# A change to a kernel

A Trainium2 kernel in raw Bass. Each change is traced through the code before it is run; then its result is given, and at the end why.

## The inputs

The reference program's inputs, by name, type and shape:

~~~text
L0_attn_x: float32 [16, 256, 128]
L0_attn_W_in: float32 [128, 512]
L0_attn_conv_w: float32 [4, 1, 256]
L0_attn_conv_b: float32 [256]
L0_attn_W_x: float32 [256, 96]
L0_attn_W_dt: float32 [64, 256]
L0_attn_b_dt: float32 [256]
L0_attn_A_log: float32 [256, 16]
L0_attn_D: float32 [256]
L0_attn_W_out: float32 [256, 128]
L0_ffn_gate_w: float32 [128, 64]
L0_ffn_gate_b: float32 [64]
L0_ffn_w1: float32 [64, 128, 512]
L0_ffn_b1: float32 [64, 512]
L0_ffn_w2: float32 [64, 512, 128]
L0_ffn_b2: float32 [64, 128]
~~~

## The kernel

This version passes the check below. Parts that the changes do not touch are left out, as marked.

~~~python
import concourse.bass as bass
from concourse import mybir
from contextlib import ExitStack
FP = mybir.dt.float32
BF = mybir.dt.bfloat16
I32 = mybir.dt.int32
U32 = mybir.dt.uint32
ALU = mybir.AluOpType
ACT = mybir.ActivationFunctionType
P = 128
T = 4096
D = 128
NI = T // P
E = 64
CAP = 64
H = 512
HC = H // P
# ... lines 18 to 21 left out
BS, SEQ = 16, 256
C2 = 2
NS = 16
DTR = 64
KC = 4
CH = 512
NQ = T // CH
# ... lines 29 to 32 left out
NCG = C2 * P // CW
# ... lines 34 to 58 left out
                  zeroed=16 * K, x_psum=PAIRS, xt=PAIRS, h_psum=PAIRS, hs=PAIRS, ht_psum=PAIRS, hb=PAIRS,
                  hT=PAIRS, y_psum=PAIRS, yo=PAIRS, gdiag=K * NI // 4 * 3, sum=8, x=8, x4=K * 8)
def macaron(nc, x_in, W_in, conv_w, conv_b, W_x, W_dt, b_dt, A_log, D_w, W_out,
            gate_w, gate_b, w1, b1, w2, b2, out):
    ctx = ExitStack()
    with ctx:
        def sb(name, shape, dt=FP):
            return ctx.enter_context(nc.sbuf_tensor(name, shape, dt))
        xn_dram = [nc.dram_tensor(f"xn_dram{f}", [T, D], FP).ap() for f in range(2)]
        y_dram = [nc.dram_tensor(f"y_dram{f}", [K * T, D], FP).ap() for f in range(2)]
        c_dram = nc.dram_tensor("c_dram", [NQ, NS, CH], FP).ap()
        dt_dram = nc.dram_tensor("dt_dram", [NQ, C2 * P, CH], FP).ap()
        b2_dram = nc.dram_tensor("b2_dram", [3, E, D], BF).ap()
        X = sb("X", [P, NI, D])
        R1 = sb("R1", [P, 4096])
        R2 = sb("R2", [P, 4096])
        BIG = sb("BIG", [P, 32768])
        ident = sb("ident", [P, P])
        zeros = sb("zeros", [P, 128])
        gw = sb("gw", [P, E])
# ... lines 79 to 85 stand in the diff
        Wdt = sb("Wdt", [DTR + 1, C2 * P])
        Wout = sb("Wout", [P, C2, D])
        An4 = sb("An4", [P, NCG, GS])
        fold64 = sb("fold64", [P, 64])
        fold32 = sb("fold32", [P, CW])
        state_more = sb("state_more", [P, 2, C2 * CH])
        stack = sb("stack", [P, T], BF)
        st = sb("st", [P, NI, 6])
        mv = sb("mv", [P, NI, 2])
        rstd = sb("rstd", [P, NI])
        nmr = sb("nmr", [P, NI])
        gate = sb("gate", [P, NI, K])
        gsum = sb("gsum", [P, NI])
        low = sb("low", [P, K, NI], BF)
        high = sb("high", [P, 1])
        earlier = sb("earlier", [P, P], BF)
        ones = sb("ones", [P, P], BF)
        one = sb("one", [1, P])
        ixb = sb("ixb", [P, K, NI], BF)
        ci = sb("ci", [P, PAIRS], I32)
        si = sb("si", [P, PAIRS], I32)
        gtmp = sb("gtmp", [P, 1])
        tok_idx = sb("tok_idx", [P, PAIRS], I32)
        row_idx = sb("row_idx", [P, PAIRS], I32)
# ... lines 110 to 113 left out
        ix8 = small[:, 896:1152].bitcast(U32).rearrange("p (i k) -> p i k", k=8)
        b2_rows = small[0:E, 1440:1440 + D]
        b2_parts = small[0:E, 1568:1568 + 3 * D // 2].bitcast(BF).rearrange("e (w d) -> e w d", w=3)
        b2_rest = small[0:E, 1760:1760 + D]
        code_sb = small[:, 1152:1152 + CAP]
        rf = small[:, 1280:1280 + 5 * PAIRS].rearrange("p (m j) -> p m j", m=5)
        XN = R1[:, :].rearrange("p (i d) -> p i d", d=D)
        XT = R2[:, :]
        wbuf = [BIG[:, 2048 * s:2048 * s + 2048] for s in range(RING)]
        wbuf += [R1[:, 2048:4096], state_more[:, :, :].rearrange("p u n -> p (u n)")]
        w1s = [w[:, 0:1024].rearrange("p (a h) -> p a h", a=2) for w in wbuf]
        w2s = [w[:, 1024:2048].rearrange("p (a c d) -> p a c d", a=2, c=HC) for w in wbuf]
        B0 = 2048 * RING
        V = R2[:, 0:3072].bitcast(BF).rearrange("p (k e i) -> p k e i", k=K, i=NI)
        mask = R2[:, 3072:3328].bitcast(BF).rearrange("p (e q) -> p e q", q=NQ)
        running = R2[:, 3328:3840].rearrange("p (e q) -> p e q", q=NQ)
        marks = BIG[:, B0:B0 + 1024].bitcast(BF).rearrange("p (e i) -> p e i", i=NI)
        prefix = BIG[:, B0 + 1024:B0 + 2048].bitcast(BF).rearrange("p (e i) -> p e i", i=NI)
        W = BIG[:, B0 + 2048:B0 + 8192].bitcast(BF)\
# ... lines 133 to 139 stand in the diff
        hb = [BIG[:, B1 + 1024 + 512 * u:B1 + 1536 + 512 * u] for u in range(2)]
        hT = [BIG[:, B1 + 2048 + 512 * u:B1 + 2560 + 512 * u].rearrange("p (c n) -> p c n", c=HC)
              for u in range(2)]
        xt = [BIG[:, B1 + 3072 + 128 * u:B1 + 3200 + 128 * u] for u in range(2)]
        yo = [BIG[:, B1 + 3328 + 128 * s:B1 + 3456 + 128 * s] for s in range(RING)]
        b2s = [BIG[0:3, B1 + 4352 + 128 * s:B1 + 4480 + 128 * s].bitcast(BF).rearrange("w (a d) -> w a d", a=2)
               for s in range(RING)]
        B2 = B1 + 4352 + 128 * RING
        iotaE = BIG[:, B2:B2 + 1024].bitcast(BF).rearrange("p (e i) -> p e i", i=NI)
        place = [BIG[:, c:c + 1024].bitcast(BF).rearrange("p (n i) -> p n i", i=NI)
                 for c in (B0, B0 + 1024, B1 + 3072)]
        assert B2 + 1024 <= 32768
        xg = [R1[:, 128 * s:128 * s + 128] for s in range(RING)]
        gdiag = [R2[:, :], BIG[:, B0:B0 + 4096], BIG[:, B0 + 4096:B0 + 8192]]
        YK = BIG[:, 0:K * 4096].rearrange("p (k i d) -> p k i d", k=K, d=D)
        dA = BIG[:, 0:6144].rearrange("p (u b g t) -> p u b g t", u=6, b=2, g=2)
        state = [BIG[:, 6144 + 1024 * u:7168 + 1024 * u] for u in range(3)]
        prod = [BIG[:, 9216 + 1024 * u:10240 + 1024 * u].rearrange("p (b g t) -> p b g t", b=2, g=2) for u in range(RP)]
        dB = [BIG[:, 16384 + 4096 * u:20480 + 4096 * u].rearrange("p (k n s) -> p k n s", k=4, n=NS) for u in range(2)]
        HH = [BIG[:, 24576 + 1024 * u:25600 + 1024 * u].rearrange("p (h t) -> p h t", h=C2) for u in range(2)]
        SG = [BIG[:, 26624 + 1024 * u:27648 + 1024 * u].rearrange("p (h t) -> p h t", h=C2) for u in range(3)]
        dtR = [w.rearrange("p (b t) -> p b t", b=2) for w in
               [BIG[:, 29696 + 512 * u:30208 + 512 * u] for u in range(6)] + [R1[:, 512 * u:512 * u + 512] for u in range(2)]]
        XTp = [R1[:, 1024 + 520 * u:1024 + 520 * u + 2 * 259].rearrange("p (b t) -> p b t", b=2) for u in range(2)]
# ... lines 164 to 167 left out
        DT, DTU = [state_more[:, u, :].rearrange("p (h t) -> p h t", h=C2) for u in range(2)]
        dT = [small[:, 1024 * u:1024 * u + 1024].rearrange("p (k c) -> p k c", k=4) for u in range(2)]
        ps = ctx.enter_context(nc.psum_tensor("ps", [P, 8, 512], FP))
        L = ps[:, 0:4, :].rearrange("p g (k e) -> p (g k) e", e=E)
        G = Sems(ctx, nc, "g")
        M = Sems(ctx, nc, "m")
# ... lines 174 to 180 left out
        def ln_vector(e, S, before_stats=None):
# ... lines 182 to 197 left out
            step(nc.vector.tensor_scalar(v, mv[:, :, 1], EPS, None, ALU.add))
            step(nc.vector.tensor_single_scalar(z.bitcast(I32), v.bitcast(I32), 1, ALU.arith_shift_right))
            step(nc.vector.tensor_scalar(rstd[:, :].bitcast(I32), z.bitcast(I32), -1.0, float(0x5F3759DF),
                                         ALU.mult, ALU.add))
            for k in range(3):
                step(nc.vector.tensor_tensor(y, rstd[:, :], rstd[:, :], ALU.mult))
                step(nc.vector.scalar_tensor_tensor(out=z, in0=y, scalar=-0.5, in1=v, op0=ALU.mult, op1=ALU.mult))
                step(nc.vector.scalar_tensor_tensor(out=rstd[:, :], in0=z, scalar=1.5, in1=rstd[:, :],
                                                    op0=ALU.add, op1=ALU.mult))
            step(nc.vector.scalar_tensor_tensor(out=nmr[:, :], in0=mv[:, :, 0], scalar=-1.0, in1=rstd[:, :],
                                                op0=ALU.mult, op1=ALU.mult))
        def ln_normalise(e, S):
            for i in range(NI):
                if i % 4 < 3:
                    nc.vector.tensor_scalar(XN[:, i, :], X[:, i, :], mv[:, i, 0:1], rstd[:, i:i + 1],
                                            ALU.subtract, ALU.mult).then_inc(S("normed"), 1)
        def ln_scalar(e, S, ST):
            e.wait_ge(*ST.at("rstd", STAT_TOTALS["rstd"]))
            for i in range(3, NI, 4):
                nc.scalar.activation(XN[:, i, :], X[:, i, :], ACT.Identity, bias=nmr[:, i:i + 1],
                                     scale=rstd[:, i:i + 1]).then_inc(S("normed_act"), 1)
# ... lines 219 to 226 left out
        def ln_copy(e, S, g):
            e.wait_ge(*S.at("transposed", g + 1))
            src = ps[:, 4 + g % 4, :].rearrange("d (k p) -> d k p", k=4)
            dst = XT.rearrange("d (i p) -> d i p", i=NI)[:, 4 * g:4 * g + 4, :]
# ... lines 231 to 238 left out
        def moe_sync(e, S, f):
# ... lines 240 to 272 left out
            if f == 0:
                for k in range(K):
                    e.dma_start(y_dram[0][k * T:(k + 1) * T, :].rearrange("(p i) d -> p i d", p=P),
                                zeros[:, :].unsqueeze(1).broadcast_to([P, 32, 128])).then_inc(S("zeroed"), 16)
# ... lines 277 to 286 left out
        def moe_scalar(e, S, LS, f):
# ... lines 288 to 292 left out
            for k in range(K):
                e.wait_ge(*S.at("V", k + 1))
                nc.scalar.activation(W[:, k, 0], V[:, k], ACT.Copy, scale=high[:, 0:1]).then_inc(S("WH"), 1)
# ... lines 296 to 308 left out
            def gate_diagonals(j, s, r):
                if s % 4 == 3:
                    return
                for k in range(K):
                    nc.scalar.activation(gdiag[k][:, bass.ds(P * j, P)], ident[:, :], ACT.Copy,
                                         scale=gate[:, bass.ds(j, 1), k]).then_inc(S("gdiag"), 1)
# ... lines 315 to 332 left out
        def moe_tensor(e, S, LS, f):
            def logits(g):
                e.wait_ge(*LS.at("xT", 2 * g + 2))
                for k in range(8):
                    i = 8 * g + k
                    last = nc.tensor.matmul(ps[:, g, E * k:E * k + E], XT[:, i * P:i * P + P], gw[:, :],
# ... lines 339 to 342 left out
            else:
                e.wait_ge(M("x"), NQ)
            for g in range(4):
                nc.tensor.matmul(ps[:, g, :], one[:, :], gb[:, :].unsqueeze(1).broadcast_to([1, 8, E]),
# ... lines 347 to 437 left out
        def moe_vector(e, S, LS, f, before_stats=None):
# ... lines 439 to 449 left out
            nc.vector.tensor_tensor(gate[:, :, :], m8[:, :, 0:K], m8[:, :, 0:1].broadcast_to([P, NI, K]),
# ... lines 451 to 453 left out
            for k in range(K):
                nc.vector.tensor_tensor(V[:, k], iotaE, ixb[:, k, :].unsqueeze(1).broadcast_to([P, E, NI]),
                                        ALU.is_equal).then_inc(S("V"), 1)
            for k in range(1, K):
# ... lines 458 to 460 left out
                nc.vector.tensor_tensor(marks, V[:, 0] if k == 1 else marks, V[:, k], ALU.add)\
                    .then_inc(S("marks"), 1)
            nc.vector.tensor_tensor(W[:, 0, 1], V[:, 0], low[:, 0, :].unsqueeze(1).broadcast_to([P, E, NI]),
                                    ALU.mult).then_inc(S("WL"), 1)
            e.wait_ge(*S.at("before", 1))
            e.wait_ge(*S.at("mask", 2))
            nc.vector.tensor_tensor_scan(running.rearrange("p e q -> p (e q)"), mask.rearrange("p e q -> p (e q)"),
                                         ps[:, 7, :], 0.0, ALU.mult, ALU.add).then_inc(S("running"), 1)
# ... lines 469 to 471 left out
            nc.vector.tensor_tensor(prefix_j[:, 0], ps[:, 4, :].rearrange("p (e q) -> p e q", q=NQ), running,
                                    ALU.add).then_inc(S("prefix"), 1)
            for j in range(1, 4):
                e.wait_ge(*S.at("prefix", j))
                nc.vector.tensor_tensor(prefix_j[:, j], prefix_j[:, j - 1], marks_j[:, j - 1], ALU.add)\
                    .then_inc(S("prefix"), 1)
            e.wait_ge(*S.at("prefix", 4))
            nc.vector.tensor_tensor(picked, V, prefix.unsqueeze(1).broadcast_to([P, K, E, NI]), ALU.mult)\
                .then_inc(S("picked"), 1)
            half = E // 2
            for n in range(6):
                e.wait_ge(*S.at("picked", n + 1))
                nc.vector.tensor_tensor(picked[:, :, 0:half], picked[:, :, 0:half], picked[:, :, half:2 * half],
                                        ALU.add).then_inc(S("picked"), 1)
                half //= 2
            e.wait_ge(*S.at("picked", 7))
            for k in range(K):
                nc.vector.tensor_tensor(place[k], iotaE, picked[:, k, 0:1, :].broadcast_to([P, CAP, NI]),
# ... lines 490 to 495 left out
            nc.vector.scalar_tensor_tensor(out=gate[:, :, :], in0=gate[:, :, :], scalar=0.5,
                                           in1=gsum[:, :].unsqueeze(2).broadcast_to([P, NI, K]),
                                           op0=ALU.mult, op1=ALU.mult).then_inc(S("gs"), 1)
# ... lines 499 to 505 left out
            base, tok, k32, row, empty = [rf[:, m, :] for m in range(5)]
# ... lines 507 to 511 left out
            nc.vector.tensor_scalar(base, high_part, float(NI), float(-NI), ALU.mult, ALU.add).then_inc(S("decode"), 1)
            e.wait_ge(*S.at("decode", 3))
            nc.vector.tensor_tensor(tok, base, si[:, :], ALU.add).then_inc(S("decode"), 1)
# ... lines 515 to 517 left out
            nc.vector.tensor_scalar(empty, high_part, 0.0, float(2 * K * T), ALU.is_equal, ALU.mult)\
                .then_inc(S("decode"), 1)
            e.wait_ge(*S.at("decode", 5))
            nc.vector.scalar_tensor_tensor(out=row, in0=k32, scalar=float(T // NI), in1=tok,
                                           op0=ALU.mult, op1=ALU.add).then_inc(S("decode"), 1)
            e.wait_ge(*S.at("decode", 8))
            nc.vector.tensor_tensor(row_idx[:, :], row, empty, ALU.add).then_inc(S("decode"), 1)
# ... lines 525 to 531 left out
            def bias1(j, s, r):
# ... lines 533 to 535 left out
                bias = b1T[:, bass.ds(2 * HC * j, 2 * HC)].unsqueeze(2).broadcast_to([P, 2 * HC, CAP])
                nc.vector.tensor_tensor(hb[s % 2].rearrange("p (c n) -> p c n", n=CAP),
                                        ps[:, 3 + s % 2, :].rearrange("p (c n) -> p c n", n=CAP), bias,
                                        ALU.add).then_inc(S("hb"), 1)
# ... lines 540 to 548 left out
        def moe_residual(e, S, f, g):
            i = 4 * g + 3
            e.wait_ge(G(f"yk{PIECE[g]}"), 16 * K * (f + 1))
            for k in range(K):
                if k:
                    e.wait_ge(*S.at("x4", K * g + k))
                nc.vector.scalar_tensor_tensor(out=X[:, i, :], in0=YK[:, k, i, :], scalar=gate[:, i, k:k + 1],
                                               in1=X[:, i, :], op0=ALU.mult, op1=ALU.add).then_inc(S("x4"), 1)
                if k == 0:
                    e.wait_ge(*S.at("sum", g + 1))
                    t = X[:, 4 * g:4 * g + 3, :].rearrange("p i d -> p (i d)")
                    nc.vector.tensor_tensor(t, t, ps[:, g, 0:3 * D], ALU.add).then_inc(S("x"), 1)
# ... lines 561 to 568 left out
        def moe_pool(e, S, LS, f):
# ... lines 570 to 576 left out
            for k in range(1, K):
                e.wait_ge(*S.at("V", k + 1))
                nc.gpsimd.tensor_tensor(W[:, k, 1], V[:, k], low[:, k, :].unsqueeze(1).broadcast_to([P, E, NI]),
                                        ALU.mult).then_inc(S("WL_pool"), 1)
# ... lines 581 to 604 left out
        def wait(e, name, value):
            if value > 0:
                e.wait_ge(M(name), value)
        def place_of(n):
            return n // 8, n // 4 % 2, n % 4
        def mamba_sync(e):
            for b in range(NQ):
                wait(e, "bc", b + 1)
                e.dma_start(c_dram[b], bc[NS:2 * NS, :]).then_inc(M("c_stored"), 16)
                wait(e, "c_stored", 16 * (b + 1))
                wait(e, "prod", STEPS * (b - 1))
                e.dma_start(Cf[b % 2].rearrange("p g b t -> p (g b t)"),
                            c_dram[b].rearrange("(s g) t -> s (g t)", s=SLOTS).unsqueeze(1)
                            .broadcast_to([SLOTS, CW, GS * CH])).then_inc(M("c_loaded"), 16)
                for h in range(C2):
                    wait(e, "dt", 2 * b + h + 1)
                    e.dma_start(dt_dram[b, h * P:h * P + P, :], DT[:, h, :]).then_inc(M("dt_stored"), 16)
                wait(e, "dt_stored", 32 * (b + 1))
                for cg in range(NCG):
                    wait(e, "dA", STEPS * (b - 1) + 8 * (cg // 4) + 4 + cg % 4 + 1)
                    e.dma_start(dtR[cg].rearrange("p b t -> p (b t)"),
                                dt_dram[b, CW * cg:CW * cg + CW, :].unsqueeze(0)
                                .broadcast_to([SLOTS, CW, CH])).then_inc(M(f"dtr{cg // 4}"), 16)
        def mamba_tensor(e):
            def transposes(f):
                wait(e, "xn", f + 1)
                wait(e, "dtuT", 2 * f - 2)
# ... lines 632 to 651 stand in the diff
                nc.tensor.matmul(ps[:, 6 + h, :], Wg[:, h * P:h * P + P], XTp[b % 2][:, :, KC - 1:KC - 1 + SEQ],
                                 start=True, stop=True).then_inc(M("gate_psum"), 1)
            def x_proj(b):
                wait(e, "gate", 2 * b + 2)
                wait(e, "h", b + 1)
                for h in range(C2):
                    last = nc.tensor.matmul(ps[0:DTR + 2 * NS, 7, :], Wx[:, h, :], HH[b % 2][:, h, :],
                                            start=(h == 0), stop=(h == C2 - 1))
                last.then_inc(M("x_psum"), 1)
            def block_of(row, k):
                return row.rearrange("p (m k) -> p k m", k=4)[:, k]
            def b_transposes(b):
                wait(e, "bc", b + 1)
                wait(e, "y", 2 * b - 2)
                for k in range(4):
                    last = nc.tensor.transpose(ps[:, 5, NS * k:NS * k + NS], block_of(bc[0:NS, :], k),
                                               ident[DTR:DTR + NS, DTR:DTR + NS])
                last.then_inc(M("bt_psum"), 1)
            def dt_proj(b, h):
# ... lines 671 to 673 left out
            def dtu_transposes(b, m):
# ... lines 675 to 679 left out
                for k in range(2):
                    for h in range(C2):
                        last = nc.tensor.transpose(ps[:, 7, C2 * P * k + P * h:C2 * P * k + P * h + P],
                                                   block_of(DTU[:, h, :], 2 * m + k), ident[:, :])
                last.then_inc(M("dtuT_psum"), 1)
            def dbu(st):
                q, n = divmod(st, STEPS)
                h, gp, j = place_of(n)
                c0 = P * h + CW * j
                wait(e, "scanned", st - 1)
                if n == 0:
                    wait(e, "diag", 4 * q + 4)
                    wait(e, "dtuT", 2 * q + 2)
                for k in range(4):
                    for b in range(2):
                        for slot in range(SLOTS):
                            n0 = GS * slot + 2 * gp
                            last = nc.tensor.matmul(
                                ps[CW * slot:CW * slot + CW, 2 * (st % 2) + b, :]
                                .rearrange("p (g s k) -> p k g s", g=2, k=4)[:, k],
                                dT[q % 2][64 * b:64 * b + 64, k, c0:c0 + CW],
                                dB[q % 2][64 * b:64 * b + 64, k, n0:n0 + 2, :], start=True, stop=True)
# ... lines 702 to 708 stand in the diff
                    wait(e, "y", 2 * q)
                wait(e, "h", q + 1)
                nc.tensor.matmul(ps[:, 4 + h, :], diagD[:, h, :], HH[q % 2][:, h, :], start=True, stop=False)\
                    .then_inc(M("skip"), 1)
            def sum_states(q, h, gp, g):
                st = STEPS * q + 8 * h + 4 * gp
                wait(e, "prod", st + 4)
                for j in range(SLOTS):
                    last = nc.tensor.matmul(ps[CW * j:CW * j + CW, 4 + h, :], fold32[:, :], prod[(st + j) % RP][:, :, g, :],
                                            start=False, stop=(gp == 1 and g == 1))
                if g == 1:
                    last.then_inc(M("summed"), 1)
            def out_proj(q, j0, j1):
                if j0 == 0:
                    wait(e, "y", 2 * q + 2)
                    wait(e, "dt", min(2 * NQ, 2 * q + 5))
                    wait(e, "dtuT", min(2 * NQ, 2 * q + 4))
                    wait(e, "x", q)
                for j in range(j0, j1):
                    for h in range(C2):
                        last = nc.tensor.matmul(ps[:, 7, P * j:P * j + P],
                                                SG[q % 3][:, h, :].rearrange("p (t j) -> p j t", j=4)[:, j],
                                                Wout[:, h, :], start=(h == 0), stop=(h == C2 - 1))
                if j1 == 4:
                    last.then_inc(M("o_psum"), 1)
            e.wait_ge(M("pads"), 4)
            e.wait_ge(M("diagD"), C2)
            for q in range(-2, NQ + 1):
                b, f = q + 1, q + 2
                run, prev, back, front = 0 <= q < NQ, q >= 1, 0 <= b < NQ, f < NQ
                for n in range(STEPS):
                    if 0 <= STEPS * q + n + 2 < STEPS * NQ:
                        dbu(STEPS * q + n + 2)
                    if n == 0:
                        if prev:
                            sum_states(q - 1, 1, 1, 0)
                        if front:
                            transposes(f)
                    if n == 1:
                        if prev:
                            sum_states(q - 1, 1, 1, 1)
                        if back:
                            gates(b, 0)
                    if n == 2 and back:
                        gates(b, 1)
                    if n == 3 and run:
                        skip(q, 0)
                    if n == 4 and run:
                        sum_states(q, 0, 0, 0)
                    if n == 5:
                        if run:
                            sum_states(q, 0, 0, 1)
                        if back:
                            x_proj(b)
                    if n == 6 and back:
                        b_transposes(b)
                    if n == 7 and back:
                        dt_proj(b, 0)
                        dt_proj(b, 1)
                    if n == 8 and run:
                        sum_states(q, 0, 1, 0)
                    if n == 9:
                        if run:
                            sum_states(q, 0, 1, 1)
                        if prev:
                            out_proj(q - 1, 0, 2)
                    if n == 10:
# ... lines 776 to 805 stand in the diff
                for j in range(4):
                    i = 4 * q + j
                    last = nc.scalar.activation(XNc[:, j, :], X[:, i, :], ACT.Identity, bias=nmr[:, i:i + 1],
                                                scale=rstd[:, i:i + 1])
                last.then_inc(M("xn"), 1)
            def xt_copy(f):
                wait(e, "t_psum", f + 1)
                wait(e, "gate_psum", 2 * f - 2)
                for bb in range(2):
                    last = nc.scalar.activation(XTp[f % 2][:, bb, KC - 1:].rearrange("d (p j) -> d j p", j=4),
                                                ps[:, 7, :].rearrange("d (j b p) -> d b j p", j=4, b=2)[:, bb],
                                                ACT.Copy)
                last.then_inc(M("XT"), 1)
# ... lines 819 to 833 stand in the diff
                    nc.scalar.activation(SG[q % 3], SG[q % 3], ACT.Silu).then_inc(M("sg"), 1)
                nc.scalar.preload_act_table_set("natural_log_exp_and_others")
            def x_parts(b):
                wait(e, "x_psum", b + 1)
                wait(e, "dt_psum", 2 * b)
                nc.scalar.activation(ts[0:DTR, :], ps[0:DTR, 7, :], ACT.Copy)
                wait(e, "bt_psum", b)
                wait(e, "c_stored", 16 * b)
                nc.scalar.activation(bc, ps[DTR:DTR + 2 * NS, 7, :], ACT.Copy).then_inc(M("bc"), 1)
            def softplus_rest(b, h):
                m = 2 * b + h + 1
                wait(e, "dt_psum", m)
                wait(e, "dtuT_psum", 2 * b)
                z = DTU[:, h, :]
                nc.scalar.activation(z, ps[:, 7 - h, :], ACT.Abs).then_inc(M("soft"), 1)
                wait(e, "soft", 3 * m - 2)
                nc.scalar.activation(z, z, ACT.Exp, scale=-1.0).then_inc(M("soft"), 1)
                wait(e, "soft", 3 * m - 1)
                nc.scalar.activation(z, z, ACT.Ln, bias=1.0).then_inc(M("soft"), 1)
            def dtu_copy(b, m):
                wait(e, "dtuT_psum", 2 * b + m + 1)
                nc.scalar.activation(dT[b % 2][:, 2 * m:2 * m + 2], ps[:, 7, :].rearrange("p (k c) -> p k c", k=2),
                                     ACT.Copy).then_inc(M("dtuT"), 1)
            def decays(st):
                q, n = divmod(st, STEPS)
                h, gp, j = place_of(n)
                cg = SLOTS * h + j
                if gp == 0 and j == 0:
                    e.wait_ge(M(f"dtr{h}"), 64 * (q + 1))
                wait(e, "scanned", st - 5)
                for g in range(2):
                    last = nc.scalar.activation(dA[:, st % 6, :, g, 1:SEQ], dtR[cg][:, :, 1:SEQ], ACT.Exp,
                                                scale=An4[:, cg, 2 * gp + g:2 * gp + g + 1])
                last.then_inc(M("dA"), 1)
            e.wait_ge(*LST[1].at("rstd", STAT_TOTALS["rstd"]))
            e.wait_ge(M("pads"), 4)
            normalise(0)
            for q in range(-2, NQ):
                b, f = q + 1, q + 2
                run, back, front = 0 <= q < NQ, 0 <= b < NQ, f < NQ
# ... lines 874 to 881 stand in the diff
                        if run or back:
                            silus(q, b, run, back)
                    if n == 3 and back:
                        gate_copy(b, 0)
                        gate_copy(b, 1)
                    if n == 6 and back:
                        x_parts(b)
                    if n == 8 and back:
                        softplus_rest(b, 0)
                    if n == 9 and back:
                        softplus_rest(b, 1)
                    if n == 10 and q + 3 < NQ:
                        normalise(q + 3)
                    if n == 12 and back:
# ... lines 896 to 903 stand in the diff
                nc.vector.memset(XTp[u][:, :, 0:KC - 1], 0.0).then_inc(M("pads"), 1)
            nc.vector.memset(ts[DTR:DTR + 1, :], 1.0).then_inc(M("pads"), 1)
            nc.vector.memset(dA[:, :, :, :, 0:1].rearrange("p u b g t -> p (u b g) t"), 0.0).then_inc(M("pads"), 1)
            def diagonal(b, k):
                wait(e, "bt_psum", b + 1)
# ... lines 909 to 914 stand in the diff
                nc.vector.scalar_tensor_tensor(out=DT[:, h, :], in0=ps[:, 7 - h, :], scalar=0.0, in1=DTU[:, h, :],
                                               op0=ALU.max, op1=ALU.add).then_inc(M("dt"), 1)
            def y_out(q, h):
                wait(e, "summed", 4 * q + 2 * h + 2)
                wait(e, "sg", q + 1)
                nc.vector.tensor_tensor(SG[q % 3][:, h, :], ps[:, 4 + h, :], SG[q % 3][:, h, :], ALU.mult)\
                    .then_inc(M("y"), 1)
            def scan(st):
                wait(e, "dA", st + 1)
                wait(e, "dbu", st + 1)
                wait(e, "prod", st - 2)
                u = 2 * (st % 2)
                nc.vector.tensor_tensor_scan(state[st % 3], dA[:, st % 6].rearrange("p b g t -> p (b g t)"),
# ... lines 928 to 934 stand in the diff
                    if run:
                        scan(STEPS * q + n)
                    if n == 2 and prev:
                        y_out(q - 1, 1)
                    if 7 <= n <= 10 and back:
                        diagonal(b, n - 7)
                    if n == 8 and back:
                        dt(b, 0)
                    if n == 10 and back:
                        dt(b, 1)
                    if n == 11:
                        if run:
# ... lines 947 to 952 stand in the diff
            nc.vector.tensor_tensor(t, t, ps[:, 7, :], ALU.add).then_inc(M("x"), 1)
        def mamba_residual_ahead(e, i):
            if i == NI - 4:
                mamba_residual(e, NQ - 1)
            if i % 4 == 0:
                e.wait_ge(M("x"), i // 4 + 1)
        def mamba_pool(e):
            def times_c(st):
                q, n = divmod(st, STEPS)
                gp = place_of(n)[1]
                wait(e, "scanned", st + 1)
                if n == 0:
                    wait(e, "c_loaded", 16 * (q + 1))
                if st >= RP:
                    wait(e, "summed", (st - RP) // 4 + 1)
                nc.gpsimd.tensor_tensor(prod[st % RP], state[st % 3].rearrange("p (b g t) -> p b g t", b=2, g=2),
                                        Cf[q % 2][:, 2 * gp:2 * gp + 2].rearrange("p g b t -> p b g t"), ALU.mult)\
                    .then_inc(M("prod"), 1)
            def dtu(b, h):
                wait(e, "dt", 2 * b + h + 1)
                wait(e, "h", b + 1)
                nc.gpsimd.tensor_tensor(DTU[:, h, :], DT[:, h, :], HH[b % 2][:, h, :], ALU.mult)\
                    .then_inc(M("dtu"), 1)
            for q in range(-1, NQ):
                for n in range(STEPS):
                    if q >= 0:
                        times_c(STEPS * q + n)
                    if q + 1 < NQ and n == 9:
                        dtu(q + 1, 0)
                    if q + 1 < NQ and n == 11:
                        dtu(q + 1, 1)
        block = ctx.enter_context(nc.Block())
        @block.sync
        def _(e):
            xv = x_in.rearrange("(q b) (r j) d -> q (b r) (j d)", b=2, j=4)
            for q in range(NQ):
                e.dma_start(X[:, 4 * q:4 * q + 4, :].rearrange("p j d -> p (j d)"), xv[q]).then_inc(G(f"x{q // 2}"), 16)
            e.dma_start(gw[:, :], gate_w).then_inc(G("gwb"), 16)
            e.dma_start(gb[:, :], gate_b.rearrange("(a n) -> a n", a=1)).then_inc(G("gwb"), 16)
            e.dma_start(rows, b1).then_inc(G("rows"), 16)
            e.dma_start(b2_rows, b2).then_inc(G("b2"), 16)
# ... lines 994 to 1004 stand in the diff
            e.dma_start(Wout[:, :, :], W_out.rearrange("(h p) n -> p h n", p=P)).then_inc(G("mw"), 16)
            e.wait_ge(G("zero"), 3)
            moe_sync(e, F[0], 0)
            for k in range(K):
                e.dma_start(y_dram[1][k * T:(k + 1) * T, :].rearrange("(p i) d -> p i d", p=P),
                            zeros[:, :].unsqueeze(1).broadcast_to([P, 32, 128])).then_inc(M("zeroed"), 16)
            mamba_sync(e)
            e.wait_ge(M("o_psum"), NQ)
            moe_sync(e, F[1], 1)
            for i0, i1 in OUT_PIECES:
                e.wait_ge(*F[1].at("x", i1 // 4))
                e.wait_ge(*F[1].at("x4", K * i1 // 4))
                ov = out.rearrange("(q b) (r j) d -> q (b r) (j d)", b=2, j=4)
                for q in range(i0 // 4, i1 // 4):
                    e.dma_start(ov[q], X[:, 4 * q:4 * q + 4, :].rearrange("p j d -> p (j d)")).then_inc(G("out"), 16)
            e.wait_ge(G("out"), 16 * NQ)
        @block.gpsimd
        def _(e):
            def expert_numbers():
                nc.gpsimd.iota(iotaE, pattern=[[1, E], [0, NI]], base=0, channel_multiplier=0,
                               allow_small_or_imprecise_dtypes=True).then_inc(G("code"), 1)
            nc.gpsimd.memset(vrow, 0.0).then_inc(G("zero"), 1)
# ... lines 1027 to 1035 left out
                           allow_small_or_imprecise_dtypes=True).then_inc(G("code"), 1)
            nc.gpsimd.memset(earlier[:, :], -1.0).then_inc(G("ones"), 1)
            nc.gpsimd.memset(ones[:, :], 1.0).then_inc(G("ones"), 1)
            nc.gpsimd.memset(one[:, :], 1.0).then_inc(G("ones"), 1)
            e.wait_ge(G("ones"), 3)
            nc.gpsimd.affine_select(out=earlier[:, :], in_=earlier[:, :], compare_op=ALU.is_gt, fill=0.0, base=1,
                                    pattern=[[-1, P]], channel_multiplier=1).then_inc(G("code"), 1)
            e.wait_ge(G("ident"), 1)
            nc.gpsimd.tensor_tensor(fold64[:, :], ident[:, 0:64], ident[:, 64:128], ALU.add).then_inc(G("fold"), 1)
            e.wait_ge(G("fold"), 1)
            nc.gpsimd.tensor_tensor(fold32[:, :], fold64[:, 0:CW], fold64[:, CW:2 * CW], ALU.add)\
                .then_inc(G("fold"), 1)
            e.wait_ge(G("b2"), 16)
            nc.gpsimd.tensor_copy(b2_parts[:, 0, :], b2_rows).then_inc(G("b2_split"), 1)
            e.wait_ge(G("b2_split"), 1)
            nc.gpsimd.tensor_tensor(b2_rest, b2_rows, b2_parts[:, 0, :], ALU.subtract).then_inc(G("b2_split"), 1)
            e.wait_ge(G("b2_split"), 2)
            nc.gpsimd.tensor_copy(b2_parts[:, 1, :], b2_rest).then_inc(G("b2_split"), 1)
            e.wait_ge(G("b2_split"), 3)
            nc.gpsimd.tensor_tensor(b2_parts[:, 2, :], b2_rest, b2_parts[:, 1, :], ALU.subtract)\
# ... lines 1056 to 1064 stand in the diff
            expert_numbers()
            moe_pool(e, F[1], LNS[1], 1)
            for s in range(RING):
                e.wait_ge(G(f"scattered{s}"), 2 * 16 * ROUNDS)
        @block.scalar
        def _(e):
            for c in range(HC):
                e.wait_ge(G("biasT"), c + 1)
                nc.scalar.activation(b1T[:, :].rearrange("p (j c a) -> p c a j", a=2, c=HC)[:, c],
                                     ps[:, 4 + c, 0:E].rearrange("p (a j) -> p a j", a=2), ACT.Copy)\
                    .then_inc(G("bias"), 1)
            for h in range(C2):
                e.wait_ge(G("vT"), h + 1)
                nc.scalar.activation(vcol[:, h, :], ps[:, 2 + h, 0:8], ACT.Copy).then_inc(G("vcol"), 1)
            e.wait_ge(G("An4"), 1)
            nc.scalar.activation(An4[:, :, :], ps[:, 1, 0:NCG * GS].rearrange("p (n g) -> p n g", g=GS), ACT.Exp)\
                .then_inc(G("A"), 1)
            e.wait_ge(G("A"), 1)
            nc.scalar.activation(An4[:, :, :], An4[:, :, :], ACT.Copy, scale=-1.0).then_inc(G("A"), 1)
            for h in range(C2):
                e.wait_ge(G("vcol"), h + 1)
                nc.scalar.activation(diagD[:, h, :], ident[:, :], ACT.Copy, scale=vcol[:, h, 1:2])\
                    .then_inc(M("diagD"), 1)
            moe_scalar(e, F[0], LNS[0], 0)
            e.wait_ge(G("A"), 2)
            mamba_scalar(e)
            moe_scalar(e, F[1], LNS[1], 1)
        @block.vector
        def _(e):
            moe_vector(e, F[0], LNS[0], 0, lambda i: e.wait_ge(G(f"x{i // 8}"), 32) if i % 8 == 0 else None)
            mamba_vector(e)
            moe_vector(e, F[1], LNS[1], 1, lambda i: mamba_residual_ahead(e, i))
            for g in range(8):
                moe_residual(e, F[1], 1, g)
        @block.tensor
        def _(e):
            e.wait_ge(G("ident"), 1)
            e.wait_ge(G("rows"), 16)
# ... lines 1103 to 1109 stand in the diff
            for h in range(C2):
                for j in range(SLOTS):
                    for slot in range(SLOTS):
                        cg = SLOTS * h + j
                        last = nc.tensor.matmul(ps[CW * slot:CW * slot + CW, 1, GS * cg:GS * cg + GS],
                                                ident[:, CW * j:CW * j + CW], An[:, h, GS * slot:GS * slot + GS],
                                                start=True, stop=True)
            last.then_inc(G("An4"), 1)
            e.wait_ge(G("vcol"), C2)
            e.wait_ge(G("A"), 1)
            e.wait_ge(G("bias"), HC)
            e.wait_ge(G("gwb"), 32)
            moe_tensor(e, F[0], LNS[0], 0)
            mamba_tensor(e)
            moe_tensor(e, F[1], LNS[1], 1)
_INS = ['L0_attn_x', 'L0_attn_W_in', 'L0_attn_conv_w', 'L0_attn_conv_b', 'L0_attn_W_x', 'L0_attn_W_dt',
        'L0_attn_b_dt', 'L0_attn_A_log', 'L0_attn_D', 'L0_attn_W_out', 'L0_ffn_gate_w', 'L0_ffn_gate_b',
        'L0_ffn_w1', 'L0_ffn_b1', 'L0_ffn_w2', 'L0_ffn_b2']
_OUTS = [((BS, SEQ, D), 'float32')]
def kernel(**inputs):
# ... lines 1130 to 1144 left out
~~~

## The check

Each version is built for the chip and then run in the instruction-level simulator with its race detector on. The run must end, and the outputs must be finite and agree with the reference within bounds. A version can fail by a data race, a semaphore race, a deadlock, NaN or inf, wrong values, a read of memory that it has not written, or a refusal by the build. The simulator fills memory that was never written with NaN and refuses most reads of bytes that still belong to an earlier tile.

## Change 1, to the kernel above

~~~diff
--- before.py
+++ after.py
@@ -79,7 +79,7 @@
         gb = sb("gb", [1, E])
         b1T = sb("b1T", [P, PAIRS * HC * 2])
         Wg = sb("Wg", [P, C2 * P])
-        Wk = sb("Wk", [P, KC, C2 * P])
+        Wr = sb("Wr", [P, C2 * P])
         vcol = sb("vcol", [P, C2, 8])
         Wx = sb("Wx", [P, C2, DTR + 2 * NS])
         diagD = sb("diagD", [P, C2, P])
@@ -133,7 +133,6 @@
             .rearrange("p (k w e i) -> p k w e i", k=K, w=2, i=NI)
         B1 = B0 + 8192
         vrow = BIG[0:8, B1:B1 + C2 * P]
-        Wraw = BIG[:, B1 + 256:B1 + 256 + C2 * P]
         An = BIG[:, B1 + 512:B1 + 512 + C2 * NS].rearrange("p (h n) -> p h n", h=C2)
         picked = BIG[:, B1:B1 + 3072].bitcast(BF).rearrange("p (k e i) -> p k e i", k=K, i=NI)
         hs = [BIG[:, B1 + 512 * u:B1 + 512 * u + 512] for u in range(2)]
@@ -632,20 +631,17 @@
                 for j in range(4):
                     last = nc.tensor.transpose(ps[:, 7, j * P:j * P + P], XNc[:, j, :], ident[:, :])
                 last.then_inc(M("t_psum"), 1)
-            def raw(f, h, k0, k1):
-                if k0 == 0 and h == 0:
-                    wait(e, "XT", f + 1)
+            def raw(f, h):
+                wait(e, "XT", f + 1)
+                if h == 0:
                     wait(e, "dt", 2 * f)
-                if k0 == 0 and h == 1:
+                else:
                     wait(e, "y", 2 * f - 3)
-                for k in range(k0, k1):
-                    last = nc.tensor.matmul(ps[:, 6 - 2 * h, :], Wk[:, k, h * P:h * P + P], XTp[f % 2][:, :, k:k + SEQ],
-                                            start=(k == 0), stop=(k == KC - 1))
-                if k1 == KC:
-                    last.then_inc(M("raw_psum"), 1)
+                nc.tensor.matmul(ps[:, 6 - 2 * h, :], Wr[:, h * P:h * P + P], XTp[f % 2][:, :, KC - 1:KC - 1 + SEQ],
+                                 start=True, stop=True).then_inc(M("raw_psum"), 1)
             def gates(b, h):
                 if h == 0:
-                    wait(e, "raw", 2 * b + 1)
+                    wait(e, "tap", 6 * b + 5)
                 else:
                     wait(e, "XT", min(NQ, b + 2))
                     wait(e, "dtuT", 2 * b)
@@ -702,7 +698,7 @@
                 last.then_inc(M("dbu"), 1)
             def skip(q, h):
                 if h == 0:
-                    wait(e, "raw", min(2 * NQ, 2 * q + 4))
+                    wait(e, "tap", min(6 * NQ, 6 * q + 12))
                     wait(e, "y", 2 * q - 1)
                 else:
                     wait(e, "diag", min(4 * NQ, 4 * q + 8))
@@ -776,30 +772,22 @@
                         if prev:
                             out_proj(q - 1, 2, 4)
                         if front:
-                            raw(f, 0, 0, 1)
+                            raw(f, 0)
                     if n == 11:
                         if run:
                             skip(q, 1)
-                        if front:
-                            raw(f, 0, 1, 2)
                     if n == 12:
                         if run:
                             sum_states(q, 1, 0, 0)
                         if back:
                             dtu_transposes(b, 0)
-                        if front:
-                            raw(f, 0, 2, 3)
                     if n == 13:
                         if run:
                             sum_states(q, 1, 0, 1)
                         if back:
                             dtu_transposes(b, 1)
                         if front:
-                            raw(f, 0, 3, 4)
-                    if n == 14 and front:
-                        raw(f, 1, 0, 2)
-                    if n == 15 and front:
-                        raw(f, 1, 2, 4)
+                            raw(f, 1)
         def mamba_scalar(e):
             def normalise(q):
                 wait(e, "t_psum", q)
@@ -819,15 +807,15 @@
             def raw_copy(f, h):
                 wait(e, "raw_psum", 2 * f + h + 1)
                 wait(e, "skip", 2 * f - 2)
-                nc.scalar.activation(HH[f % 2][:, h, :], ps[:, 6 - 2 * h, :], ACT.Identity, bias=vcol[:, h, 0:1])\
-                    .then_inc(M("raw"), 1)
+                nc.scalar.activation(HH[f % 2][:, h, :], ps[:, 6 - 2 * h, :], ACT.Identity, bias=vcol[:, h, 0:1],
+                                     scale=vcol[:, h, 1 + KC:2 + KC]).then_inc(M("raw"), 1)
             def gate_copy(b, h):
                 wait(e, "gate_psum", 2 * b + h + 1)
                 wait(e, "o_psum", b - 2)
                 nc.scalar.activation(SG[b % 3][:, h, :], ps[:, 6 + h, :], ACT.Copy).then_inc(M("gate"), 1)
             def silus(q, b, run, back):
                 if back:
-                    wait(e, "raw", 2 * b + 2)
+                    wait(e, "tap", 6 * b + 6)
                     nc.scalar.activation(HH[b % 2], HH[b % 2], ACT.Silu).then_inc(M("h"), 1)
                 if run:
                     wait(e, "gate", 2 * q + 2)
@@ -874,8 +862,6 @@
                 for n in range(STEPS):
                     if 0 <= STEPS * q + n + 4 < STEPS * NQ:
                         decays(STEPS * q + n + 4)
-                    if n == 0 and back:
-                        raw_copy(b, 1)
                     if n == 1:
                         if front:
                             xt_copy(f)
@@ -896,8 +882,10 @@
                         dtu_copy(b, 0)
                     if n == 13 and back:
                         dtu_copy(b, 1)
+                    if n == 11 and front:
+                        raw_copy(f, 0)
                     if n == 14 and front:
-                        raw_copy(f, 0)
+                        raw_copy(f, 1)
         def mamba_vector(e):
             ln_vector(e, LST[1], lambda i: moe_residual_ahead(e, F[0], i))
             for u in range(2):
@@ -909,6 +897,16 @@
                 nc.vector.tensor_tensor(dB[b % 2][:, k], fold64[:, :].unsqueeze(1).broadcast_to([P, NS, 64]),
                                         ps[:, 5, NS * k:NS * k + NS].unsqueeze(2).broadcast_to([P, NS, 64]), ALU.mult)\
                     .then_inc(M("diag"), 1)
+            def tap(f, k):
+                back = KC - 1 - k
+                for h in range(C2):
+                    wait(e, "raw", 2 * f + h + 1)
+                    if k:
+                        wait(e, "tap", 6 * f + 2 * (k - 1) + h + 1)
+                    o = HH[f % 2][:, h, :].rearrange("p (b t) -> p b t", b=2)[:, :, back:]
+                    row = ps[:, 6 - 2 * h, :].rearrange("p (b t) -> p b t", b=2)[:, :, 0:SEQ - back]
+                    nc.vector.scalar_tensor_tensor(out=o, in0=row, scalar=vcol[:, h, 2 + k:3 + k], in1=o,
+                                                   op0=ALU.mult, op1=ALU.add).then_inc(M("tap"), 1)
             def dt(b, h):
                 wait(e, "soft", 3 * (2 * b + h + 1))
                 wait(e, "dt_stored", 32 * b)
@@ -928,7 +926,7 @@
                                              ps[:, u:u + 2, :].rearrange("p b n -> p (b n)"), 0.0, ALU.mult, ALU.add)\
                     .then_inc(M("scanned"), 1)
             wait(e, "pads", 4)
-            for q in range(-1, NQ + 1):
+            for q in range(-2, NQ + 1):
                 b = q + 1
                 run, prev, back = 0 <= q < NQ, q >= 1, 0 <= b < NQ
                 for n in range(STEPS):
@@ -947,6 +945,9 @@
                             y_out(q, 0)
                         if prev and run:
                             mamba_residual(e, q - 1)
+                    if n == 15 and q + 2 < NQ:
+                        for k in range(KC - 1):
+                            tap(q + 2, k)
         def mamba_residual(e, q):
             e.wait_ge(M("o_psum"), q + 1)
             t = X[:, 4 * q:4 * q + 4, :].rearrange("p i d -> p (i d)")
@@ -994,11 +995,10 @@
             e.wait_ge(G("zero"), 1)
             for k, v in enumerate((conv_b, D_w)):
                 e.dma_start(vrow[k:k + 1, :], v.rearrange("(a c) -> a c", a=1)).then_inc(G("vr"), 16)
+            e.dma_start(vrow[2:2 + KC, :], conv_w.rearrange("k o c -> k (o c)")).then_inc(G("vr"), 16)
             e.dma_start(An[:, :, :], A_log.rearrange("(h p) n -> p h n", p=P)).then_inc(G("vr"), 16)
-            e.dma_start(Wraw, W_in[:, 0:C2 * P]).then_inc(G("mw"), 16)
+            e.dma_start(Wr[:, :], W_in[:, 0:C2 * P]).then_inc(G("mw"), 16)
             e.dma_start(Wg[:, :], W_in[:, C2 * P:2 * C2 * P]).then_inc(G("mw"), 16)
-            e.dma_start(Wk[:, :, :].rearrange("p k c -> p (k c)"),
-                        conv_w.rearrange("k o c -> o (k c)").broadcast_to([P, KC * C2 * P])).then_inc(G("mw"), 16)
             e.dma_start(Wx[:, :, :], W_x.rearrange("(h p) n -> p h n", p=P)).then_inc(G("mw"), 16)
             e.dma_start(Wdt[0:DTR, :], W_dt).then_inc(G("mw"), 16)
             e.dma_start(Wdt[DTR:DTR + 1, :], b_dt.rearrange("(a c) -> a c", a=1)).then_inc(G("mw"), 16)
@@ -1056,9 +1056,6 @@
                 .then_inc(G("b2_split"), 1)
             e.wait_ge(G("b2_split"), 4)
             e.dma_start(b2_dram.rearrange("w e d -> e w d"), b2_parts).then_inc(G("b2_stored"), 16)
-            e.wait_ge(G("mw"), 16 * 7)
-            nc.gpsimd.tensor_tensor(Wk[:, :, :], Wk[:, :, :], Wraw.unsqueeze(1).broadcast_to([P, KC, C2 * P]),
-                                    ALU.mult).then_inc(G("Wk"), 1)
             moe_pool(e, F[0], LNS[0], 0)
             mamba_pool(e)
             e.wait_ge(M("o_psum"), NQ)
@@ -1103,7 +1100,7 @@
             for c in range(HC):
                 nc.tensor.transpose(ps[:, 4 + c, 0:E], rows.rearrange("e (p c) -> e c p", c=HC)[:, c, :],
                                     ident[0:E, 0:E]).then_inc(G("biasT"), 1)
-            e.wait_ge(G("vr"), 16 * 3)
+            e.wait_ge(G("vr"), 16 * 4)
             for h in range(C2):
                 nc.tensor.transpose(ps[:, 2 + h, 0:8], vrow[:, h * P:(h + 1) * P], ident[0:8, 0:8])\
                     .then_inc(G("vT"), 1)
~~~

### Trace

1. Hunks, in order.
- `Wk` [P, 4, 256] becomes `Wr` [P, 256]; `Wraw` in BIG at B1+256 goes.
- `raw(f, h)`: one matmul into bank 6 (h=0) or bank 4 (h=1); `gates` and `skip` wait on the new semaphore `tap`.
- Tensor schedule: raw(f,0) at n=10, raw(f,1) at n=13.
- `raw_copy` gains a scale from column 5 of `vcol`; `silus` waits on `tap`.
- Scalar schedule: raw_copy(f,0) at n=11, raw_copy(f,1) at n=14.
- Vector: new `tap(f, k)`, called at n=15; the loop starts at q=-2.
- Sync: conv_w goes to rows 2..5 of `vrow` (on `vr`), W_in goes to `Wr` (on `mw`), the `Wk` DMA goes.
- GpSimd: `e.wait_ge(G("mw"), 16 * 7)` and the `Wk` product with its increment go.
- Tensor: the `vr` wait rises from 48 to 64.

2. Is the arithmetic the same? The old tap k multiplied x[t+k-3]. The new base is scale column 1+KC=5, which is row 5 of `vrow`, i.e. conv_w[3], plus conv_b from column 0. Tap k uses column 2+k and back=3-k, adding ps[t-back] into HH[t] for t>=back. k=0 gives columns 2 and back 3; k=2 gives column 4 and back 1. Both batches are split by `(b t)`, so no value crosses a sequence. The operation matches.

3. Are the coefficients loaded? `vrow` takes conv_b, D_w, conv_w and `An` makes the fourth DMA: 4*16=64, matching `16 * 4`. The transposes read all eight rows, rows 6 and 7 being zeros from the memset that sync waits for by `G("zero"), 1`. Vector reads `vcol` only after `raw`, which ScalarE raises after its own `vcol` copies and its waits on `vcol`. Closed.

4. Tap counts. tap(f,k), half h is increment 6f+2k+h+1. For f=0 they are 1..6, for f=3 19..24, for f=7 43..48. The wait for k=1, h=0 is 6f+1, the previous write of the same half, so the in-place read after write is ordered. `gates(b, 0)` overwrites bank 6 and waits 6b+5, the last h=0 read. `skip(q, 0)` overwrites bank 4 and waits 6q+12, the last h=1 read of f=q+1; for q=7 the min gives 48. `silus` waits 6b+6. All exact.

5. Bank conflicts? tap h=0 waits raw 2f+1 while ScalarE may still read bank 4, a different bank. Before raw(f,0) overwrites bank 6, dt 2f means dt(b,1) has read it. Before raw(f,1) overwrites bank 4, y 2f-3=2q+1 is y_out(q,0). Both close. The operands are also legal: one PSUM input, one SBUF input, one [P,1] scalar, FP32 output in SBUF.

6. Does HH get overwritten early? raw_copy(f,h) waits skip 2f-2=2q+2, the last skip of q=f-2. Pool's dtu for that chunk belongs to the prior round, before the tensor transposes of DTU. Their waits are in the left-out lines 675 to 679, and this relation is not altered. Closed as far as printed.

7. Deadlock in the middle round q=3? Scalar n=11 has issued decays(63), so dA reaches 64, then blocks on skip 8. Tensor n=11 first runs dbu(61), waiting scanned 60; vector n=11 scan(59) needs dA 60, present. Then skip(3,1) needs diag 20, raised by vector through n=10. Tensor n=13 raw(5,1) needs y 7, from vector n=11. Scalar n=14 copies it. Vector n=15 runs scan(63) and then tap(5,·). Tensor n=15 dbu(65) needs scanned 64, available before tap. No cycle appears.

8. Ends. q=-2: vector has run, prev and back false, so only tap(0,·) at n=15; raw 2 comes from scalar in its q=-2 round. Last: q=5 gives tap(7,·); q=6 has 8<8 false. Closed.

9. Removed waits. The weights still arrive by six DMAs on `mw`: Wr, Wg, Wx, Wdt, the b_dt row and Wout, total 96. Who now waits for them? Formerly the Pool line `e.wait_ge(G("mw"), 16 * 7)` preceded `moe_pool(e, F[0], ...)`, so every later Pool increment, `WL_pool` among them, carried the DMAs' completion to other engines. That line is deleted and nothing in the diff replaces it.

10. Is the order supplied elsewhere? The tensor block waits ident, rows, `vr` 64, vcol, A, bias, gwb. `mamba_tensor` begins with `M("pads"), 4` and `M("diagD"), C2`. `raw` waits XT and dt or y; none of these depends on the `Wr` DMA. `pads` are vector memsets, XT is a scalar copy of transposes of X. The same holds for `gates` reading `Wg`, `x_proj` reading `Wx` and `out_proj` reading `Wout`. Sync itself has no printed wait on `mw`.

11. Does a later DMA on the sync queue finishing imply that the `mw` ones landed? The Trainium skill's DMA page says completion is not FIFO per issuing engine and that the ordering an author has is the completion semaphore. So the DMA write of `Wr` and the first matmul of `raw(0,0)` have no wait on `mw` between them. The race detector looks at order, not at timing.

12. Could a left-out line wait? Parts of `moe_sync`, `moe_scalar`, `moe_tensor`, `moe_vector` and `moe_pool` are left out. A retained wait for `mw` 112 would never be met with 96, and a retained wait on `G("Wk")` would never be met either, since its only printed increment is gone; those would hang. In the old code the vector write of `picked` over `Wraw` also needed some order after the Pool product. Only an unseen `mw` wait at 96 would rescue the version. Nothing printed shows one.

13. Weighing: the conv arithmetic, tap counts and schedule hold. The first fault on printed lines is the loss of the only visible wait for the mixer's weight DMAs, so matmuls read `Wr`, `Wg`, `Wx`, `Wdt` and `Wout` with no wait on `mw` before them. A hang from a leftover wait is the second possibility. The forecast is a data race.

Verdict before the run: it fails with a data race (chance of passing: 14 in 100).

### Result

The version failed with a semaphore race.

~~~text
SemaphoreRace: The program ends on core 0 but no engine of the core is ordered after these semaphore increments. Wait for each on core 0 before the program ends (a plain Pool drain also waits for Pool's own DMAs):
  semaphore $109 g_mw: SP (I-73) (incremented it to 80), SP (I-74) (incremented it to 96)
~~~

## Trying a fix

Steps 9 to 11 found this lost wait. `g_mw` rises by 16 for each of six SP DMAs; I-73 is the `b_dt` row at 80, I-74 `Wout` at 96. The last reader block, TensorE, reads all five weight tensors, so it should wait for 96 itself.

~~~diff
--- before.py
+++ after.py
@@ -1118,4 +1118,5 @@
             e.wait_ge(G("gwb"), 32)
             moe_tensor(e, F[0], LNS[0], 0)
+            e.wait_ge(G("mw"), 16 * 6)
             mamba_tensor(e)
             moe_tensor(e, F[1], LNS[1], 1)
~~~

TensorE now waits for all six completions before the first `raw`, which orders `Wr`, `Wg`, `Wx`, `Wdt` with its bias row, and `Wout`, and leaves no `mw` increment unawaited. Sync issues these DMAs before `moe_sync`, so 96 is reached and no cycle arises. The removed Pool wait protected no other printed buffer, since `Wraw` is gone. What remains is a fault in left-out lines or one in the new tap schedule that the first message hid. Chance of passing: 85 in 100.

The patched version passed the check.

The run confirms that a wait for the full 96 clears the message and that the tap schedule completes within bounds; the patched version was not run on a chip. The patch cures the fault and keeps the whole change. It gives up any overlap of these loads with TensorE's mixer work. That TensorE reads `Wdt` was a guess at left-out lines: the body of `dt_proj` is not printed.

## Why change 1 failed

The deciding rule is the one the message states: each DMA's increment must have an engine ordered after it before the program ends. Before the change, the Pool line for 16 * 7 met it for all seven loads, and it likely protected TensorE's reads too, through Pool's later increments. Why the increments to 16 through 64 are not listed is not settled by the printed evidence.

The Trainium skill's DMA page makes the full completion count the proof that data has landed.

The trace in hindsight. Steps 9 to 11 found the deleted wait and counted six DMAs and 96 correctly. Step 13 went wrong: "The forecast is a data race." It assumed that the weight reads were unordered and would be reported first, and did not ask whether anything consumes the `mw` increments before the program ends. Printed code shows such waits: sync closes with `e.wait_ge(G("out"), 16 * NQ)` and Pool with `e.wait_ge(G(f"scattered{s}"), 2 * 16 * ROUNDS)`. After the deletion no printed line does this for `mw`, which points to the semaphore answer.

Step 10 is loose: `XT` comes from transposes of the normalised `XNc`, not of `X`. Step 12 raised a hang from a leftover wait; the program reached its end, so that did not occur. The message does not name the reads of steps 10 and 11.

To carry over. When a change deletes the compute step that held the only wait on a group of load DMAs, recount the remaining loads and check two things: that the readers are ordered after the full count, by their own wait or through another engine's, and that some engine is ordered after every increment before the program ends, since this checker reports the latter as a semaphore race.
